# Decoder layer: selective scan, masked cross-attention and routed experts

A Trainium2 kernel in raw Bass, and a series of changes to it. Each change is traced through the code, then its result is given.

The kernel runs three blocks in turn over 2048 tokens: a selective scan, a masked cross-attention over 1601 context rows, and a 16-way expert layer. The residual stays in `x_res` throughout. In the attention block `tiles` drives every engine through software-pipelined steps, one 128-token tile per step, with two slots for `sc`, `pr` and `xn2`. The expert block walks four chunks of 512 tokens with 16 items each; the tensor engine forms the products, the scalar engine applies Silu and takes the high parts of `t1`, and the vector engine multiplies and takes its low parts. Order between the engines comes from hand-written semaphores, whose counts inside the loops are functions of the loop index.

## The inputs

The reference program's inputs, by name, type and shape:

~~~text
x: float32 [1, 2048, 256]
ctx_1024: float32 [1, 1601, 256]
mask_BxSxS2_ik1: int32 [1, 2048, 1601]
L0_attn_W_in: float32 [256, 1024]
L0_attn_conv_w: float32 [512, 4]
L0_attn_conv_b: float32 [512]
L0_attn_W_x: float32 [512, 32]
L0_attn_W_dt: float32 [16, 512]
L0_attn_b_dt: float32 [512]
L0_attn_A_log: float32 [512, 16]
L0_attn_D: float32 [512]
L0_attn_W_out: float32 [512, 256]
L0_xattn_Wq: float32 [256, 256]
L0_xattn_bq: float32 [256]
L0_xattn_Wk: float32 [256, 256]
L0_xattn_bk: float32 [256]
L0_xattn_Wv: float32 [256, 256]
L0_xattn_bv: float32 [256]
L0_ffn_router_w: float32 [256, 16]
L0_ffn_router_bias: float32 [16]
L0_ffn_expert_gate_w: float32 [15, 256, 128]
L0_ffn_expert_up_w: float32 [15, 256, 128]
L0_ffn_expert_down_w: float32 [15, 128, 256]
L0_ffn_conv_w: float32 [128, 256, 3]
L0_ffn_shared_up_w: float32 [256, 128]
L0_ffn_shared_down_w: float32 [128, 256]
~~~

## The kernel

This version passes the check below. Parts that the changes do not touch are left out, as marked.

~~~python
import concourse.bass as bass
from concourse import mybir
from contextlib import ExitStack
F32 = mybir.dt.float32
F32R = mybir.dt.float32r
I32 = mybir.dt.int32
U32 = mybir.dt.uint32
ALU = mybir.AluOpType
ACT = mybir.ActivationFunctionType
AXX = mybir.AxisListType.X
ds = bass.ds
P = 128
BANK = 512
SEQ = 2048
DM = 256
KE = DM // P
NT = SEQ // P
EPS = 1e-5
DI = 512
KM = DI // P
NS = 16
NTAP = 4
HALF = SEQ // 2
HT = HALF // P
CH = BANK
CHT = CH // P
QC = P // 32
NG = NS // QC
TILES = KM * NG * QC
SK = 1601
KC = (SK + P - 1) // P
SKP = KC * P
SKE = SK + SK % 2
NEG = -1.0e10
SCALE = 1.0 / 16.0
NE = 16
NX = NE - 1
FI = 128
KS = 3
NCH = SEQ // BANK
def plain(dve, spare, n):
    dve.memset(spare[:, n:n + 1], 0.0)
def chain(eng, sem, base):
    n = [0]
    def link(ins):
        n[0] += 1
        ins.then_inc(sem, 1)
        eng.wait_ge(sem, base + n[0])
    return link, n
def scan_block(nc, x, w, x_res, ident, power, spare, ps):
    LINKS = 30
    ALINKS = 8
    with ExitStack() as ctx:
        def sb(name, shape, dt=F32, stack=ctx):
            return stack.enter_context(nc.sbuf_tensor(name, shape, dt))
        def sem(name):
            return ctx.enter_context(nc.semaphore(name))
# ... lines 58 to 77 left out
        dt_rep = sb("dt_rep", [P, 2, QC, HALF])
        with ExitStack() as front:
            w_raw = sb("w_raw", [P, KE, 2 * DI], F32, front)
            xn = sb("xn", [P, CHT, DM], F32, front)
# ... lines 82 to 89 left out
            u = sb("u", [P, KM, CH], F32, front)
        with ExitStack() as rings:
            pu = sb("pu", [P, 2, HT, P], F32, rings)
            da = sb("da", [P, 4, HALF], F32, rings)
# ... lines 94 to 119 left out
        proj_ps, x1_done = sem("proj_ps"), sem("x1_done")
        block = ctx.enter_context(nc.Block())
        @block.sync
        def _(sp_):
            xv = x[0].rearrange("(n p) d -> p n d", p=P)
            sp_.dma_start(x_res[:, 0:CHT, :], xv[:, 0:CHT, :]).then_inc(x_in, 16)
            sp_.dma_start(w_raw[:, :, :], w["W_in"].rearrange("(k p) n -> p k n", p=P)).then_inc(s_win, 16)
            sp_.dma_start(conv_w[:, :, :], w["conv_w"].rearrange("(m p) k -> p m k", p=P)).then_inc(s_small, 16)
            sp_.dma_start(conv_b[:, :], w["conv_b"].rearrange("(m p) -> p m", p=P), allow_slow_non_contiguous=True).then_inc(s_small, 16)
            sp_.dma_start(d_skip[:, :], w["D"].rearrange("(m p) -> p m", p=P), allow_slow_non_contiguous=True).then_inc(s_small, 16)
            sp_.dma_start(w_x[:, :, :], w["W_x"].rearrange("(m p) n -> p m n", p=P)).then_inc(s_small, 16)
            sp_.dma_start(w_out[:, :, :], w["W_out"].rearrange("(m p) n -> p m n", p=P)).then_inc(s_small, 16)
            for q in range(QC):
                sp_.dma_start(a_log[32 * q:32 * q + 32, :, :],
                              w["A_log"].rearrange("(b p) n -> p b n", p=32)).then_inc(s_alog, 16)
            sp_.wait_ge(s_zero, 1)
            sp_.dma_start(w_dt[0:NS, :], w["W_dt"]).then_inc(s_small, 16)
            sp_.dma_start(w_dt[32:33, :], w["b_dt"].rearrange("(a n) -> a n", a=1)).then_inc(s_small, 16)
            sp_.dma_start(x_res[:, CHT:, :], xv[:, CHT:, :]).then_inc(x_rest, 16)
            with sp_.Fori(0, 2) as H:
                sp_.wait_ge(dt_ready, 2 * H + 2)
                for B in range(KM):
                    sp_.wait_ge(rep_used[B % 2], 2 * H + B // 2)
                    for j in range(QC):
                        for q in range(QC):
                            sp_.dma_start(dt_rep[32 * q:32 * q + 32, B % 2, j, :],
                                          dt[32 * j:32 * j + 32, B, :]).then_inc(rep_in[B % 2], 16)
# ... lines 147 to 172 left out
        def _(act):
            act.wait_ge(s_alog, 16 * QC)
            act.activation(a_log[:, :, :], a_log[:, :, :], ACT.Exp).then_inc(a_exp, 1)
            with act.Fori(0, 2) as H:
                link, n = chain(act, act_link, H * ALINKS)
                for c in range(2):
# ... lines 179 to 230 left out
        def _(dve):
# ... lines 232 to 251 left out
            with dve.Fori(0, 2) as H:
                link, n = chain(dve, dve_link, H * LINKS)
                for c in range(2):
                    q = 2 * H + c
                    cols = slice(c * CH, (c + 1) * CH)
                    if c == 0:
                        dve.wait_ge(x_in, 16)
                    else:
                        dve.wait_ge(x_rest, 16)
                    dve.wait_ge(xnT_ps, q)
                    for t in range(CHT):
                        last = dve.bn_stats(stats[:, t, :], x_res[:, ds(q * CHT + t, 1), :])
                    link(last)
                    plain(dve, spare, 0)
                    for t in range(CHT):
                        last = dve.bn_aggr(mv[:, t, :], stats[:, t, :])
                    last.then_inc(mv_ready, 1)
                    dve.wait_ge(rstd_ready, q + 1)
                    for t in range(CHT):
                        last = dve.tensor_scalar(xn[:, t, :], x_res[:, ds(q * CHT + t, 1), :].rearrange("p a d -> p (a d)"),
                                                 mv[:, t, 0:1], rstd[:, t:t + 1], ALU.subtract, ALU.mult)
                    last.then_inc(xn_ready, 1)
                    for k in range(KE):
                        dve.wait_ge(hi_ready, 2 * q + k + 1)
                        dve.tensor_tensor(xnT_lo[:, k, :], psT[:, k, :], xnT_hi[:, k, :].bitcast(F32),
                                          ALU.subtract).then_inc(lo_ready, 1)
# ... lines 278 to 310 left out
                gate(KM - 1)
                for t in range(HT):
                    dve.wait_ge(proj_ps, HT * H + t + 1)
                    row = x_res[:, ds(H * HT + t, 1), :].rearrange("p a d -> p (a d)")
                    dve.tensor_tensor(row, psM[:, t % 2, 0:DM], row, ALU.add).then_inc(x1_done, 1)
                assert n[0] == LINKS, n
        @block.tensor
        def _(pe):
            pe.wait_ge(ident_ok, 1)
            pe.wait_ge(w_ready, 2)
            pe.wait_ge(consts_ready, 1)
            pe.wait_ge(s_small, 16 * 7)
            with pe.Fori(0, 2) as H:
                for c in range(2):
                    q = 2 * H + c
                    pe.wait_ge(x1_done, HT * H)
                    pe.wait_ge(xn_ready, q + 1)
                    pe.wait_ge(lo_ready, 2 * q)
                    for t in range(CHT):
                        for k in range(KE):
                            last = pe.transpose(psT[:, k, t * P:(t + 1) * P], xn[:, t, k * P:(k + 1) * P], ident[:, :])
                    last.then_inc(xnT_ps, 1)
                    pe.wait_ge(lo_ready, 2 * q + 2)
                    for m in range(2 * KM):
                        pe.wait_ge(mm_evac, 10 * q + max(m - 1, 0))
# ... lines 336 to 393 left out
def attention_block(nc, ctx_in, mask, w, x_res, xn3, x3_hi, x3_lo, ident, spare, ps):
    GRP = [(g * 4, min(g * 4 + 4, KC)) for g in range((KC + 3) // 4)]
    NGRP = len(GRP)
    SPLIT = [(0, 2 * BANK), (2 * BANK, SK)]
    KCOL = [(a * P, min(b * P, SKP)) for a, b in GRP]
    SCOL = [(n * BANK, min((n + 1) * BANK, SKE)) for n in range(NGRP)]
    with ExitStack() as ctx:
        def sb(name, shape, dt=F32, stack=ctx):
            return stack.enter_context(nc.sbuf_tensor(name, shape, dt))
        def sem(name):
            return ctx.enter_context(nc.semaphore(name))
# ... lines 405 to 411 left out
        q_hi, q_lo = sb("q_hi", [P, 2, KE, P], F32R), sb("q_lo", [P, 2, KE, P], F32R)
        stats = sb("attn_stats", [P, NT, 6])
        mv = sb("attn_mv", [P, NT, 2])
        xn2 = sb("xn2", [P, 2, DM])
        xn3s = sb("xn3s", [P, 2, DM])
        stats3, mv3s, rstd3s = sb("stats3", [P, 2, 6]), sb("mv3s", [P, 2, 2]), sb("rstd3s", [P, 2])
        rstd = sb("attn_rstd", [P, NT])
        eps = sb("eps3", [P, 1])
        powers = sb("attn_powers", [P, NT])
        mx, nb, rs, rinv = sb("mx", [P, 2]), sb("nb", [P, 2]), sb("rs", [P, 2]), sb("rinv", [P, 2])
        mask_sb = sb("mask_sb", [P, 2, SK], I32)
        with ExitStack() as prep:
            c_raw = sb("c_raw", [P, KC, DM], F32, prep)
            c_hi, c_lo = sb("c_hi", [P, KE, SKP], F32R, prep), sb("c_lo", [P, KE, SKP], F32R, prep)
            wk_hi, wk_lo = sb("wk_hi", [P, KE, DM], F32R, prep), sb("wk_lo", [P, KE, DM], F32R, prep)
            wv_hi, wv_lo = sb("wv_hi", [P, KE, DM], F32R, prep), sb("wv_lo", [P, KE, DM], F32R, prep)
        with ExitStack() as rings:
            sc = sb("sc", [P, 2, SK], F32, rings)
            pr = sb("pr", [P, 2, SKP], F32, rings)
# ... lines 431 to 447 left out
        MASK_LINKS, X2_LINKS = 2, 3
        wq_items = [(bank[0].rearrange("p (k n) -> p k n", k=KE), wqT[:, :, :], None, None)]
        wkv_items = [(bank[n].rearrange("p (k n) -> p k n", k=KE), hi[:, :, :], lo[:, :, :], None)
                     for n, (hi, lo) in ((1, (wk_hi, wk_lo)), (2, (wv_hi, wv_lo)))]
        ctx_items = [(bank[(3 + n) % 8][:, 0:b - a], c_hi[:, k, a:b], c_lo[:, k, a:b], None)
                     for n, (k, (a, b)) in enumerate([(k, ab) for k in range(KE) for ab in KCOL])]
        k_items = [(bank[(3 + n) % 8][:, 0:b - a], k_hi[:, m, a:b], k_lo[:, m, a:b], bk[:, m:m + 1])
                   for n, (m, (a, b)) in enumerate([(m, ab) for m in range(KE) for ab in KCOL])]
        v_items = [(bank[(3 + n) % 8][:, 0:DM], v_hi[:, c, :], v_lo[:, c, :], None) for n in range(KC) for c in [n]]
        items = wq_items + wkv_items + ctx_items + k_items + v_items
        block = ctx.enter_context(nc.Block())
        def tiles(eng, step):
            for i in (-2, -1, 0, 1):
                step(i, i // 2, i % 2)
            with eng.Fori(0, (NT - 4) // 2) as I:
                for p in range(2):
                    step(2 * I + 2 + p, I + 1, p)
            for i in range(NT - 2, NT + 2):
                step(i, i // 2, i % 2)
        def on(i, d, lo=0, hi=NT):
            return not isinstance(i, int) or lo <= i + d < hi
        @block.sync
        def _(sp_):
            sp_.wait_ge(c_zero, 1)
            sp_.dma_start(c_raw[:, 0:KC - 1, :], ctx_in[0, 0:(KC - 1) * P, :].rearrange("(n p) d -> p n d", p=P)).then_inc(c_in, 16)
            sp_.dma_start(c_raw[0:SK - (KC - 1) * P, KC - 1, :], ctx_in[0, (KC - 1) * P:, :]).then_inc(c_in, 16)
            for n, name in enumerate(("Wq", "Wk", "Wv")):
                sp_.dma_start(w_raw[:, n, :, :], w[name].rearrange("(k p) e -> p k e", p=P)).then_inc(w_in, 16)
            for t, name in ((bq, "bq"), (bk, "bk")):
                sp_.dma_start(t[:, :], w[name].rearrange("(k p) -> p k", p=P), allow_slow_non_contiguous=True).then_inc(b_in, 16)
            sp_.dma_start(bv[:, :], w["bv"].rearrange("(a n) -> a n", a=1).to_broadcast([P, DM])).then_inc(b_in, 16)
            def step(i, n, par):
                if on(i, 0):
                    if not isinstance(i, int) or i >= 2:
                        sp_.wait_ge(masked, 2 * (i - 1))
                    sp_.dma_start(mask_sb[:, par, :], mask[0, ds(i * P, P), :]).then_inc(mask_in[par], 16)
            tiles(sp_, step)
        @block.gpsimd
        def _(pool):
            pool.memset(c_raw[:, KC - 1, :], 0.0).then_inc(c_zero, 1)
            pool.memset(eps[:, :], EPS)
            pool.memset(powers[:, :], -0.5).then_inc(ve2, 1)
            pool.wait_ge(mv2, 1)
            pool.tensor_scalar(rstd[:, :], mv[:, :, 1], EPS, None, ALU.add).then_inc(ve2, 1)
            pool.wait_ge(ve2, 2)
            pool.tensor_tensor(rstd[:, :], rstd[:, :], powers[:, :], ALU.pow).then_inc(rstd2, 1)
            pool.wait_ge(b_in, 48)
            pool.wait_ge(prep_lo, len(items) - 1)
            pool.wait_ge(prep_ps, len(items))
            for par in range(2):
                pool.memset(pr[:, par, SK:], 0.0).then_inc(pad_zero, 1)
            def step(i, n, par):
                if on(i, 0):
                    if not isinstance(i, int) or i >= 1:
                        pool.wait_ge(exp_done, i)
                    pool.wait_ge(xn2_ready, i + 1)
                    row = x_res[:, ds(i, 1), :].rearrange("p a d -> p (a d)")
                    pool.tensor_tensor(row, row, bv[:, :], ALU.add).then_inc(bv_added, 1)
                if on(i, 1):
                    pool.memset(sc[:, 1 - par, :], NEG / SCALE).then_inc(filled, 1)
                if on(i, -1):
                    pool.wait_ge(mv3, i)
                    pool.tensor_tensor(rstd3s[:, 1 - par:2 - par], mv3s[:, 1 - par, 1:2], eps[:, :], ALU.add).then_inc(ve3, 1)
                    pool.wait_ge(ve3, i)
                    pool.tensor_tensor(rstd3s[:, 1 - par:2 - par], rstd3s[:, 1 - par:2 - par], powers[:, 0:1], ALU.pow).then_inc(rstd3, 1)
            tiles(pool, step)
        @block.scalar
        def _(act):
            act.wait_ge(b_in, 48)
            for n, (src, hi, lo, bias) in enumerate(items):
                act.wait_ge(prep_ps, n + 1)
                if bias is None:
                    act.activation(hi, src, ACT.Copy).then_inc(prep_hi, 1)
                else:
                    act.activation(hi, src, ACT.Identity, bias=bias).then_inc(prep_hi, 1)
            def step(i, n, par):
                if on(i, -1):
                    if not isinstance(i, int) or i >= 3:
                        act.wait_ge(pv_ps, i - 2)
                    for g, (a, b) in enumerate(GRP):
                        act.wait_ge(pt_ps, NGRP * (i - 1) + g + 1)
                        act.activation(p_hi[:, 1 - par, a:b, :], psP[g % 2][:, 0:(b - a) * P], ACT.Copy).then_inc(pthi_ready, 1)
                if on(i, -2):
                    act.wait_ge(xn3_ready, 3 * (i - 1))
                    act.activation(xn3[:, ds(i - 2, 1), :].rearrange("p a d -> p (a d)"), xn3s[:, par, :],
                                   ACT.Copy).then_inc(xn3_kept, 1)
                    act.wait_ge(x3_ps, i - 1)
                    act.activation(x3_hi[:, :, ds((i - 2) * P + KS - 1, P)], psA[:, 0:KE * P].rearrange("p (k n) -> p k n", k=KE),
                                   ACT.Copy).then_inc(x3hi_ready, 1)
                if on(i, 1):
                    act.wait_ge(xq_ps, i + 2)
                    act.activation(xqT[:, :, :], psA[:, 0:KE * P].rearrange("p (k n) -> p k n", k=KE), ACT.Copy).then_inc(xq_ready, 1)
                    act.wait_ge(q_ps, i + 2)
                    if not isinstance(i, int) or i >= 1:
                        act.wait_ge(scores_ps, 2 * i)
                    for m in range(KE):
                        act.activation(q_hi[:, 1 - par, m, :], psA[:, (KE + m) * P:(KE + m + 1) * P], ACT.Identity,
                                       bias=bq[:, m:m + 1]).then_inc(qhi_ready, 1)
                if on(i, 0):
                    act.wait_ge(nb_ready, i + 1)
                    if isinstance(i, int) and i < 2:
                        act.wait_ge(pad_zero, 2)
                    else:
                        act.wait_ge(pt_ps, NGRP * (i - 1))
                    act.activation(pr[:, par, 0:SK], sc[:, par, :], ACT.Exp, bias=nb[:, par:par + 1], scale=SCALE,
                                   accum_out=rs[:, par:par + 1]).then_inc(exp_done, 1)
            tiles(act, step)
        @block.vector
        def _(dve):
            for t in range(NT):
                last = dve.bn_stats(stats[:, t, :], x_res[:, t, :])
            last.then_inc(dve_link, 1)
            dve.wait_ge(dve_link, 1)
            for t in range(NT):
                last = dve.bn_aggr(mv[:, t, :], stats[:, t, :])
            last.then_inc(mv2, 1)
# ... lines 564 to 567 left out
            for n, (src, hi, lo, bias) in enumerate(items):
# ... lines 569 to 571 left out
                if bias is None:
                    dve.tensor_tensor(lo, src, hi.bitcast(F32), ALU.subtract).then_inc(prep_lo, 1)
                else:
                    dve.scalar_tensor_tensor(lo, src, bias, hi.bitcast(F32), ALU.add, ALU.subtract).then_inc(prep_lo, 1)
                done += 1
            def step(i, n, par):
                if on(i, -1):
                    if not isinstance(i, int) or i >= 3:
                        dve.wait_ge(pv_ps, i - 2)
                    for g, (a, b) in enumerate(GRP):
                        dve.wait_ge(pthi_ready, NGRP * (i - 1) + g + 1)
                        dve.tensor_tensor(p_lo[:, 1 - par, a:b, :], psP[g % 2][:, 0:(b - a) * P],
                                          p_hi[:, 1 - par, a:b, :].bitcast(F32), ALU.subtract).then_inc(ptlo_ready, 1)
                if on(i, -2):
                    dve.wait_ge(x3hi_ready, i - 1)
                    cols = ds((i - 2) * P + KS - 1, P)
                    dve.tensor_tensor(x3_lo[:, :, cols], psA[:, 0:KE * P].rearrange("p (k n) -> p k n", k=KE),
                                      x3_hi[:, :, cols].bitcast(F32), ALU.subtract).then_inc(x3lo_ready, 1)
                if on(i, 0):
                    dve.wait_ge(filled, i + 1)
                    dve.wait_ge(mask_in[par], 16 * (n + 1))
                    for s, (a, b) in enumerate(SPLIT):
                        dve.wait_ge(scores_ps, 2 * i + s + 1)
                        plain(dve, spare, 1 + s)
                        dve.copy_predicated(sc[:, par, a:b], mask_sb[:, par, a:b], psS[:, a:b]).then_inc(masked, 1)
                    dve.wait_ge(masked, 2 * i + 2)
                    dve.reduce_max(mx[:, par:par + 1], sc[:, par, :], AXX).then_inc(dve_link, 1)
                    dve.wait_ge(dve_link, i + 2)
                    dve.tensor_scalar(nb[:, par:par + 1], mx[:, par:par + 1], -SCALE, None, ALU.mult).then_inc(nb_ready, 1)
                if on(i, 1):
                    dve.wait_ge(qhi_ready, KE * (i + 2))
                    for m in range(KE):
                        dve.scalar_tensor_tensor(q_lo[:, 1 - par, m, :], psA[:, (KE + m) * P:(KE + m + 1) * P], bq[:, m:m + 1],
                                                 q_hi[:, 1 - par, m, :].bitcast(F32), ALU.add, ALU.subtract).then_inc(qlo_ready, 1)
                if on(i, -1):
                    o = 1 - par
                    row = x_res[:, ds(i - 1, 1), :].rearrange("p a d -> p (a d)")
                    dve.wait_ge(exp_done, i)
                    dve.reciprocal(rinv[:, o:o + 1], rs[:, o:o + 1]).then_inc(x2_link, 1)
                    dve.wait_ge(x2_link, 3 * i - 2)
                    dve.wait_ge(pv_ps, i)
                    dve.wait_ge(bv_added, i)
                    dve.scalar_tensor_tensor(row, psO[:, 0:DM], rinv[:, o:o + 1], row, ALU.mult, ALU.add).then_inc(x2_ready, 1)
                    dve.wait_ge(x2_ready, i)
                    plain(dve, spare, 3)
                    dve.bn_stats(stats3[:, o, :], row).then_inc(x2_link, 1)
                    dve.wait_ge(x2_link, 3 * i - 1)
                    plain(dve, spare, 4)
                    dve.bn_aggr(mv3s[:, o, :], stats3[:, o, :]).then_inc(mv3, 1)
                    dve.wait_ge(mv3, i)
                    dve.wait_ge(rstd3, i)
                    if not isinstance(i, int) or i >= 3:
                        dve.wait_ge(x3_ps, i - 2)
                        dve.wait_ge(xn3_kept, i - 2)
                    dve.tensor_scalar(xn3s[:, o, :], row, mv3s[:, o, 0:1], rstd3s[:, o:o + 1],
                                      ALU.subtract, ALU.mult).then_inc(x2_link, 1)
                if on(i, 2):
                    if not isinstance(i, int) or i >= 0:
                        dve.wait_ge(xq_ps, i + 1)
                    dve.tensor_scalar(xn2[:, par, :], x_res[:, ds(i + 2, 1), :].rearrange("p a d -> p (a d)"),
                                      mv[:, ds(i + 2, 1), 0:1].rearrange("p a d -> p (a d)"), rstd[:, ds(i + 2, 1)],
                                      ALU.subtract, ALU.mult).then_inc(xn2_ready, 1)
            x2_link = xn3_ready
            tiles(dve, step)
        @block.tensor
        def _(pe):
# ... lines 638 to 682 left out
            pe.wait_ge(prep_lo, len(items) - 1)
            def step(i, n, par):
                if on(i, -1):
                    pe.wait_ge(exp_done, i)
                    for g, (a, b) in enumerate(GRP):
                        if not isinstance(i, int) or i > 1 or g > 1:
                            pe.wait_ge(ptlo_ready, NGRP * (i - 1) + g - 1)
                        for c in range(a, b):
                            last = pe.transpose(psP[g % 2][:, (c - a) * P:(c - a + 1) * P],
                                                pr[:, 1 - par, c * P:(c + 1) * P], ident[:, :])
                        last.then_inc(pt_ps, 1)
                if on(i, -2):
                    pe.wait_ge(xn3_ready, 3 * (i - 1))
                    if on(i, 0):
                        pe.wait_ge(qlo_ready, KE * (i + 1))
                    if not isinstance(i, int) or i >= 3:
                        pe.wait_ge(x3lo_ready, i - 2)
                    for k in range(KE):
                        last = pe.transpose(psA[:, k * P:(k + 1) * P], xn3s[:, par, k * P:(k + 1) * P], ident[:, :])
                    last.then_inc(x3_ps, 1)
                if on(i, 1):
                    if not isinstance(i, int) or i >= 2:
                        pe.wait_ge(x3lo_ready, i - 1)
                    if not isinstance(i, int) or i >= 0:
                        pe.wait_ge(qlo_ready, KE * (i + 1))
                    pe.wait_ge(xn2_ready, i + 2)
                    for k in range(KE):
                        last = pe.transpose(psA[:, k * P:(k + 1) * P], xn2[:, 1 - par, k * P:(k + 1) * P], ident[:, :])
                    last.then_inc(xq_ps, 1)
                if on(i, 0):
                    pe.wait_ge(qlo_ready, KE * (i + 1))
                    for s, (a, b) in enumerate(SCOL):
                        if s % 2 == 0 and (not isinstance(i, int) or i >= 1):
                            pe.wait_ge(masked, 2 * (i - 1) + s // 2 + 1)
                        for k in range(KE):
                            last = products(psS[:, a:b], (q_hi[:, par, k, :], q_lo[:, par, k, :]),
                                            (k_hi[:, k, a:b], k_lo[:, k, a:b]), k == 0, k == KE - 1)
                        if s % 2 == 1:
                            last.then_inc(scores_ps, 1)
                if on(i, 1):
                    pe.wait_ge(xq_ready, i + 2)
                    for m in range(KE):
                        for k in range(KE):
                            last = pe.matmul(psA[:, (KE + m) * P:(KE + m + 1) * P], wqT[:, k, m * P:(m + 1) * P], xqT[:, k, :],
                                             start=(k == 0), stop=(k == KE - 1))
                    last.then_inc(q_ps, 1)
                if on(i, -1):
                    if not isinstance(i, int) or i >= 2:
                        pe.wait_ge(x2_ready, i - 1)
                    for g, (a, b) in enumerate(GRP):
                        pe.wait_ge(ptlo_ready, NGRP * (i - 1) + g + 1)
                        for c in range(a, b):
                            last = products(psO[:, 0:DM], (p_hi[:, 1 - par, c, :], p_lo[:, 1 - par, c, :]),
                                            (v_hi[:, c, :], v_lo[:, c, :]), c == 0, c == KC - 1)
                    last.then_inc(pv_ps, 1)
            tiles(pe, step)
def expert_block(nc, w, x_res, xn3, x3_hi, x3_lo, ident, ps, out):
    WE = 2 * KE * FI + DM
    RING = 3
    ITEMS = NE
    with ExitStack() as ctx:
        def sb(name, shape, dt=F32, stack=ctx):
            return stack.enter_context(nc.sbuf_tensor(name, shape, dt))
        def sem(name):
            return ctx.enter_context(nc.semaphore(name))
# ... lines 748 to 754 left out
        r_w, r_b = sb("r_w", [P, KE, NE]), sb("r_b", [P, NE])
        lg = sb("lg", [P, NT, NE])
        top, top_at = sb("top", [P, NT, 8]), sb("top_at", [P, NT, 8], U32)
        at_f, ids = sb("at_f", [P, NT, 2]), sb("ids", [P, NE])
        ex = sb("ex", [P, NT, NE])
        sm, pp, den = sb("sm", [P, NT]), sb("pp", [P, 2, NT]), sb("den", [P, NT])
        cmb, cmb_hi = sb("cmb", [P, NT, 2 * NE]), sb("cmb_hi", [P, NT, NE], F32R)
        cT = sb("cT", [2 * NE, SEQ], F32R)
        row = sb("row", [2 * NE, NE, P], F32R)
        oT = sb("oT", [P, KE, BANK])
        with ExitStack() as early:
            cv_raw = sb("cv_raw", [P, DM, KS], F32, early)
        o_sb = sb("o_sb", [P, 2, 2, DM])
# ... lines 768 to 776 left out
        route_link = sem("route_link")
        gate_ps, up_ps, c_ps, sg_ready, t1_ready, t2_ready = (sem("gate_ps"), sem("up_ps"), sem("c_ps"), sem("sg_ready"),
                                                              sem("t1_ready"), sem("t2_ready"))
        hhi_ready, h_ready, down_done = sem("hhi_ready"), sem("h_ready"), sem("down_done")
        oT_ready, oB_ps, o_ready = sem("oT_ready"), sem("oB_ps"), sem("o_ready")
        stored = [sem(f"stored{i}") for i in range(2)]
        block = ctx.enter_context(nc.Block())
        @block.sync
        def _(sp_):
# ... lines 786 to 801 left out
            sp_.dma_start(cv_raw[:, :, :], w["conv_w"]).then_inc(cv_in, 16)
            with sp_.Fori(1, NX // RING) as E:
                for slot in range(RING):
                    sp_.wait_ge(w_ready, RING * E + slot - RING + 1)
                    load(RING * E + slot, slot)
            with sp_.Fori(0, NCH) as c:
                for t in range(2):
                    sp_.wait_ge(o_ready, 2 * c + t + 1)
# ... lines 810 to 814 left out
        def _(pool):
            pool.iota(ids[:, :], pattern=[[1, NE]], base=0, channel_multiplier=0,
                      allow_small_or_imprecise_dtypes=True).then_inc(ids_made, 1)
            pool.memset(row[:, :, :].bitcast(F32), 0.0).then_inc(row_made, 1)
            for n in range(2):
                pool.wait_ge(row_made, n + 1)
                pool.affine_select(out=row[:, :, :], in_=row[:, :, :].bitcast(F32), compare_op=ALU.not_equal, fill=1.0, base=-NE * n,
                                   pattern=[[-1, NE], [0, P]], channel_multiplier=1).then_inc(row_made, 1)
            with pool.Fori(0, NX // RING) as E:
                for slot in range(RING):
                    e = RING * E + slot
                    pool.wait_ge(w_in[slot], 48 * (E + 1))
                    hi = w_hi[:, ds(e, 1), :].rearrange("p a n -> p (a n)")
                    lo = w_lo[:, ds(e, 1), :].rearrange("p a n -> p (a n)")
                    pool.wait_ge(whi_ready, e + 1)
                    pool.tensor_tensor(lo, w_raw[:, slot, :], hi.bitcast(F32), ALU.subtract).then_inc(w_ready, 1)
        @block.scalar
        def _(act):
            act.wait_ge(lg_max, 1)
            act.activation(ex[:, :, :], ex[:, :, :], ACT.Exp).then_inc(lg_exp, 1)
            act.activation(pp[:, 1, :], pp[:, 1, :], ACT.Exp).then_inc(lg_exp, 1)
            act.wait_ge(cT_ps, 1)
            act.activation(cT[:, :], ps[0:2 * NE, 4 * BANK:8 * BANK], ACT.Copy).then_inc(cT_ready, 1)
            def hi_part(c, e):
                i = c * ITEMS + e
                act.wait_ge(t2_ready, i + 1)
                act.wait_ge(down_done, i - 1 if e >= 2 else c * ITEMS)
                act.activation(h_hi[:, e % 2, :], t1[:, e % 2, :], ACT.Copy).then_inc(hhi_ready, 1)
            with act.Fori(0, NCH) as c:
                for e in range(ITEMS):
                    i = c * ITEMS + e
                    s = e % 2
                    act.wait_ge(gate_ps, i + 1)
                    if e >= 2:
                        act.wait_ge(t1_ready, i - 1)
                    else:
                        act.wait_ge(t1_ready, c * ITEMS)
                    act.activation(sg[:, s, :], psG[s], ACT.Silu).then_inc(sg_ready, 1)
                    if e >= 1:
                        hi_part(c, e - 1)
                hi_part(c, ITEMS - 1)
                act.wait_ge(down_done, (c + 1) * ITEMS)
                act.wait_ge(oB_ps, 2 * c)
                act.activation(oT[:, :, :], ps[:, 6 * BANK:8 * BANK], ACT.Copy).then_inc(oT_ready, 1)
        @block.vector
        def _(dve):
            def routed_hi(e, slot, n):
                dve.wait_ge(w_in[slot], n)
                dve.tensor_copy(w_hi[:, ds(e, 1), :].rearrange("p a n -> p (a n)"), w_raw[:, slot, :]).then_inc(whi_ready, 1)
            for e in range(RING):
                routed_hi(e, e, 48)
            dve.wait_ge(lg_ps, 1)
            dve.wait_ge(r_in, 32)
            link, n = chain(dve, route_link, 0)
            link(dve.tensor_tensor(lg[:, :, :], bank[4][:, 0:NT * NE].rearrange("p (t e) -> p t e", t=NT),
                                   r_b[:, :].unsqueeze(1).to_broadcast([P, NT, NE]), ALU.add))
            for t in range(NT):
                last = dve.max(top[:, t, :], lg[:, t, :])
            link(last)
            dve.tensor_tensor(ex[:, :, :], lg[:, :, :], top[:, :, 0:1].to_broadcast([P, NT, NE]), ALU.subtract)
            dve.tensor_tensor(pp[:, 1, :], top[:, :, 1], top[:, :, 0], ALU.subtract).then_inc(lg_max, 1)
            for t in range(NT):
                last = dve.max_index(top_at[:, t, :], top[:, t, :], lg[:, t, :])
            link(last)
# ... lines 879 to 884 left out
            link(dve.reciprocal(den[:, :], den[:, :]))
            link(dve.tensor_tensor(pp[:, :, :], pp[:, :, :], den[:, :].unsqueeze(1).to_broadcast([P, 2, NT]), ALU.mult))
            dve.wait_ge(ids_made, 1)
            idb = ids[:, :].unsqueeze(1).to_broadcast([P, NT, NE])
            for n2, dst in ((0, cmb[:, :, 0:NE]), (1, ex[:, :, :])):
                link(dve.tensor_tensor(dst, idb, at_f[:, :, n2:n2 + 1].to_broadcast([P, NT, NE]), ALU.is_equal))
                link(dve.tensor_tensor(dst, dst, pp[:, n2, :].unsqueeze(2).to_broadcast([P, NT, NE]), ALU.mult))
            link(dve.tensor_tensor(cmb[:, :, 0:NE], cmb[:, :, 0:NE], ex[:, :, :], ALU.add))
            for t in range(NT):
                dve.scalar_tensor_tensor(x_res[:, t, :], xn3[:, t, :], cmb[:, t, NX:NE], x_res[:, t, :], ALU.mult, ALU.add)
            link(dve.tensor_copy(cmb_hi[:, :, :], cmb[:, :, 0:NE]))
            link(dve.tensor_tensor(cmb[:, :, NE:], cmb[:, :, 0:NE], cmb_hi[:, :, :].bitcast(F32), ALU.subtract))
            dve.tensor_copy(cmb[:, :, 0:NE], cmb_hi[:, :, :].bitcast(F32)).then_inc(cmb_ready, 1)
            with dve.Fori(1, NX // RING) as E:
                for slot in range(RING):
                    routed_hi(RING * E + slot, slot, 48 * (E + 1))
# ... lines 901 to 905 left out
                src = bank[2 + k][:, 0:KS * P].rearrange("p (t n) -> p t n", t=KS)
                dve.wait_ge(cv_ps, k + 1)
                dve.tensor_copy(cv_hi[:, :, k, :], src).then_inc(cv_split, 1)
                dve.wait_ge(cv_split, 2 * k + 1)
                dve.tensor_tensor(cv_lo[:, :, k, :], src, cv_hi[:, :, k, :].bitcast(F32), ALU.subtract).then_inc(cv_split, 1)
            with dve.Fori(0, NCH) as c:
                for e in range(ITEMS + 1):
                    if e < ITEMS:
                        i = c * ITEMS + e
                        s = e % 2
                        dve.wait_ge(up_ps, i + 1)
                        dve.wait_ge(sg_ready, i + 1)
                        dve.wait_ge(h_ready, i - 1 if e >= 2 else c * ITEMS)
                        dve.tensor_tensor(t1[:, s, :], sg[:, s, :], psU[s], ALU.mult).then_inc(t1_ready, 1)
                        dve.wait_ge(t1_ready, i + 1)
                        if e < NX:
                            dve.wait_ge(c_ps, c * NX + e + 1)
                            dve.tensor_tensor(t1[:, s, :], t1[:, s, :], psC[s], ALU.mult).then_inc(t2_ready, 1)
                        else:
                            dve.sem_inc(t2_ready, 1)
                    if e >= 1:
                        i = c * ITEMS + e - 1
                        s = (e - 1) % 2
                        dve.wait_ge(hhi_ready, i + 1)
                        dve.tensor_tensor(h_lo[:, s, :], t1[:, s, :], h_hi[:, s, :].bitcast(F32), ALU.subtract).then_inc(h_ready, 1)
                for t in range(2):
                    dve.wait_ge(oB_ps, 2 * c + t + 1)
                    dve.wait_ge(stored[t], 16 * c)
                    dve.tensor_tensor(o_sb[:, t, :, :], psC[t].rearrange("p (n d) -> p n d", n=2),
                                      x_res[:, ds(CHT * c + 2 * t, 2), :], ALU.add).then_inc(o_ready, 1)
        @block.tensor
        def _(pe):
# ... lines 938 to 943 left out
            pe.wait_ge(r_in, 32)
            for t in range(NT):
                cols = slice(KS - 1 + t * P, KS - 1 + (t + 1) * P)
                for n, (k, part) in enumerate([(k, part) for k in range(KE) for part in x3]):
# ... lines 948 to 955 left out
            pe.wait_ge(cmb_ready, 1)
            for t in range(NT):
                last = pe.transpose(ps[0:2 * NE, 4 * BANK + t * P:4 * BANK + (t + 1) * P], cmb[:, t, :], ident[:, :])
            last.then_inc(cT_ps, 1)
# ... lines 960 to 962 left out
            pe.wait_ge(sh_split, 2)
            with pe.Fori(0, NCH) as c:
                def cols(shift=KS - 1):
                    return ds(c * BANK + shift, BANK)
                def down(e):
                    i = c * ITEMS + e
                    pe.wait_ge(h_ready, i + 1)
                    if e == 0:
                        pe.wait_ge(oT_ready, c)
                    for m in range(KE):
                        sl = slice(2 * KE * FI + m * P, 2 * KE * FI + (m + 1) * P)
                        wd = ((w_hi[:, e, sl], w_lo[:, e, sl]) if e < NX else
                              (sh_hi[:, KE * FI + m * P:KE * FI + (m + 1) * P], sh_lo[:, KE * FI + m * P:KE * FI + (m + 1) * P]))
                        last = products(psO[m], [(wd, (h_hi[:, e % 2, :], h_lo[:, e % 2, :]))], e == 0, e == ITEMS - 1)
                    last.then_inc(down_done, 1)
                for e in range(ITEMS):
                    i = c * ITEMS + e
                    s = e % 2
                    mov = [(x3_hi[:, k, cols()], x3_lo[:, k, cols()]) for k in range(KE)]
                    if e < NX:
                        pe.wait_ge(w_ready, e + 1)
                        gate, up = ([(tuple(x[:, e, (o + k) * FI:(o + k + 1) * FI] for x in (w_hi, w_lo)), mov[k])
                                     for k in range(KE)] for o in (0, KE))
                    else:
                        gate = [(tuple(x[:, tap, k, :] for x in (cv_hi, cv_lo)), (x3_hi[:, k, cols(tap)], x3_lo[:, k, cols(tap)]))
                                for tap in range(KS) for k in range(KE)]
                        up = [(tuple(x[:, k * FI:(k + 1) * FI] for x in (sh_hi, sh_lo)), mov[k]) for k in range(KE)]
                    pe.wait_ge(sg_ready, i - 1 if e >= 2 else c * ITEMS)
                    products(psG[s], gate, True, True).then_inc(gate_ps, 1)
                    pe.wait_ge(t2_ready, i - 1 if e >= 2 else c * ITEMS)
                    if e < 2:
                        pe.wait_ge(o_ready, 2 * c)
# ... lines 995 to 997 left out
                    if e >= 1:
                        down(e - 1)
                down(ITEMS - 1)
                pe.wait_ge(oT_ready, c + 1)
                pe.wait_ge(t2_ready, c * ITEMS + ITEMS)
                for t in range(2):
                    for r in range(2):
                        for k in range(KE):
                            last = pe.transpose(psC[t][:, r * DM + k * P:r * DM + (k + 1) * P],
                                                oT[:, k, (2 * t + r) * P:(2 * t + r + 1) * P], ident[:, :])
                    last.then_inc(oB_ps, 1)
def decoder_layer(nc, ins, out):
    with ExitStack() as keep:
        x_res = keep.enter_context(nc.sbuf_tensor("x_res", [P, NT, DM], F32))
        ident = keep.enter_context(nc.sbuf_tensor("ident", [P, P], F32))
        power = keep.enter_context(nc.sbuf_tensor("power", [P, CHT], F32))
        spare = keep.enter_context(nc.sbuf_tensor("spare", [P, 5], F32))
        ps = keep.enter_context(nc.psum_tensor("ps", [P, 8 * BANK], F32))
        def part(prefix):
            return {k[len(prefix):]: v for k, v in ins.items() if k.startswith(prefix)}
        scan_block(nc, ins["x"], part("L0_attn_"), x_res, ident, power, spare, ps)
        x3_hi = keep.enter_context(nc.sbuf_tensor("x3_hi", [P, KE, KS - 1 + SEQ], F32R))
        x3_lo = keep.enter_context(nc.sbuf_tensor("x3_lo", [P, KE, KS - 1 + SEQ], F32R))
        with nc.sbuf_tensor("xn3", [P, NT, DM], F32) as xn3:
            attention_block(nc, ins["ctx_1024"], ins["mask_BxSxS2_ik1"], part("L0_xattn_"), x_res, xn3, x3_hi, x3_lo,
                            ident, spare, ps)
        expert_block(nc, part("L0_ffn_"), x_res, xn3, x3_hi, x3_lo, ident, ps, out)
def kernel(**inputs):
    import numpy as _np
    import concourse.bacc as _bacc
    from concourse import mybir as _mybir
    from concourse.bass_utils import run_bass_kernel_spmd as _run
    nc = _bacc.Bacc("TRN2", target_bir_lowering=False, num_devices=1)
    arrays, ins = {}, {}
    for name, value in inputs.items():
        a = _np.ascontiguousarray(value)
        arrays[f"in_{name}_dram"] = a
        ins[name] = nc.dram_tensor(f"in_{name}_dram", a.shape, _mybir.dt.from_np(a.dtype), kind="ExternalInput").ap()
    out = nc.dram_tensor("out_0_dram", (1, SEQ, DM), F32, kind="ExternalOutput").ap()
# ... lines 1037 to 1040 left out
~~~

## The check

Each version is built for the chip and then run in the instruction-level simulator with its race detector on. The run must end, and the outputs must be finite and agree with the reference within bounds. A version can fail by a data race (a PSUM bank conflict among them), a semaphore race, a deadlock, NaN or inf, wrong values, a read of memory that it has not written, or a refusal by the build. The simulator fills memory that was never written with NaN and refuses most reads of bytes that still belong to an earlier tile.

## Change 1, to the kernel above

~~~diff
--- before.py
+++ after.py
@@ -38,8 +38,8 @@
 FI = 128
 KS = 3
 NCH = SEQ // BANK
-def plain(dve, spare, n):
-    dve.memset(spare[:, n:n + 1], 0.0)
+def plain(dve, spare):
+    dve.memset(spare[:, 0:1], 0.0)
 def chain(eng, sem, base):
     n = [0]
     def link(ins):
@@ -262,7 +262,7 @@
                     for t in range(CHT):
                         last = dve.bn_stats(stats[:, t, :], x_res[:, ds(q * CHT + t, 1), :])
                     link(last)
-                    plain(dve, spare, 0)
+                    plain(dve, spare)
                     for t in range(CHT):
                         last = dve.bn_aggr(mv[:, t, :], stats[:, t, :])
                     last.then_inc(mv_ready, 1)
@@ -592,7 +592,7 @@
                     dve.wait_ge(mask_in[par], 16 * (n + 1))
                     for s, (a, b) in enumerate(SPLIT):
                         dve.wait_ge(scores_ps, 2 * i + s + 1)
-                        plain(dve, spare, 1 + s)
+                        plain(dve, spare)
                         dve.copy_predicated(sc[:, par, a:b], mask_sb[:, par, a:b], psS[:, a:b]).then_inc(masked, 1)
                     dve.wait_ge(masked, 2 * i + 2)
                     dve.reduce_max(mx[:, par:par + 1], sc[:, par, :], AXX).then_inc(dve_link, 1)
@@ -613,10 +613,10 @@
                     dve.wait_ge(bv_added, i)
                     dve.scalar_tensor_tensor(row, psO[:, 0:DM], rinv[:, o:o + 1], row, ALU.mult, ALU.add).then_inc(x2_ready, 1)
                     dve.wait_ge(x2_ready, i)
-                    plain(dve, spare, 3)
+                    plain(dve, spare)
                     dve.bn_stats(stats3[:, o, :], row).then_inc(x2_link, 1)
                     dve.wait_ge(x2_link, 3 * i - 1)
-                    plain(dve, spare, 4)
+                    plain(dve, spare)
                     dve.bn_aggr(mv3s[:, o, :], stats3[:, o, :]).then_inc(mv3, 1)
                     dve.wait_ge(mv3, i)
                     dve.wait_ge(rstd3, i)
@@ -1011,7 +1011,7 @@
         x_res = keep.enter_context(nc.sbuf_tensor("x_res", [P, NT, DM], F32))
         ident = keep.enter_context(nc.sbuf_tensor("ident", [P, P], F32))
         power = keep.enter_context(nc.sbuf_tensor("power", [P, CHT], F32))
-        spare = keep.enter_context(nc.sbuf_tensor("spare", [P, 5], F32))
+        spare = keep.enter_context(nc.sbuf_tensor("spare", [P, 1], F32))
         ps = keep.enter_context(nc.psum_tensor("ps", [P, 8 * BANK], F32))
         def part(prefix):
             return {k[len(prefix):]: v for k, v in ins.items() if k.startswith(prefix)}
~~~

The change makes every `plain` call clear `spare[:, 0:1]` instead of a column of its own, and shrinks `spare` from five columns to one. Two things are to be checked: whether the two memsets of `spare[:, 0:1]` in the `SPLIT` loop are ordered against each other, and whether the memsets before `bn_stats` and `bn_aggr` on `stats3` are each ordered after the previous write of that column.

In the `SPLIT` loop the vector engine issues `plain` and then `copy_predicated`, twice per step. The memset carries no increment. `copy_predicated` raises `masked`, but the vector engine waits for that only after the loop, at `dve.wait_ge(masked, 2 * i + 2)`. The only wait between the two memsets is the one on `scores_ps`. At step 0 the tensor engine skips its own `masked` wait. The newest vector result it has awaited is `xn2_ready` at 2, from the `xn2` write issued just before the first memset. So `scores_ps` at 2 does not cover that memset.

Before `bn_stats` stands `dve.wait_ge(x2_ready, i)`, on an instruction issued after the loop's memsets. Before `bn_aggr` stands `x2_link` at 3i - 1, raised by `bn_stats`. The Trainium skill page "PSUM — Partial Sum Buffer" gives VectorE a strict FIFO queue with increments on completion, so both hold. They begin at step 1.

Step 0 therefore writes `spare[:, 0:1]` twice without order, a data race. Both writes store 0.0, so a chip would hold the same value; only the check's rule is broken.

Verdict: it fails with a data race.

Result: the version failed with a data race.

~~~text
RaceCondition: Single-core race (core 0)
WRITE(spare) without proper synchronization with prior op WRITE(spare) which is DVE instruction #375, but this WRITE is only synchronized with DVE instructions through #374.
Prior Instruction I-3554 : DVE Memset wait:S[scores_ps]>=1 out=[dt.float32@spare_set:[[1, 128], [1, 1]]] mode=Const constant=0 
Current Instruction I-3557 : DVE Memset wait:S[scores_ps]>=2 out=[dt.float32@spare_set:[[1, 128], [1, 1]]] mode=Const constant=0 
~~~

## Change 2, to the kernel above

~~~diff
--- before.py
+++ after.py
@@ -847,8 +847,6 @@
                     act.wait_ge(gate_ps, i + 1)
                     if e >= 2:
                         act.wait_ge(t1_ready, i - 1)
-                    else:
-                        act.wait_ge(t1_ready, c * ITEMS)
                     act.activation(sg[:, s, :], psG[s], ACT.Silu).then_inc(sg_ready, 1)
                     if e >= 1:
                         hi_part(c, e - 1)
~~~

The change removes the scalar engine's wait on `t1_ready` before it writes `sg` for the first two experts of each chunk. Two things are to be checked: whether the vector engine's reads of both `sg` slots in the previous chunk are complete before those writes, and whether the `t2_ready` count that `hi_part` awaits for the last expert implies that expert's `t1` product is complete.

The `sg` slots have one printed reader, the vector product `dve.tensor_tensor(t1[:, s, :], sg[:, s, :], psU[s], ALU.mult)`, which raises `t1_ready`. Before chunk c, the last reads are those of experts 14 (slot 0) and 15 (slot 1) of chunk c - 1. The scalar engine ends that chunk with `hi_part(c, ITEMS - 1)`, which waits for `t2_ready` at 16c, and then waits for `down_done` at 16c. The tensor engine raises the sixteenth `down_done` of that chunk in `down(15)`, after `h_ready` at 16c, and the vector engine issues each `h_lo` behind a wait that follows the product. Both waits precede the new `sg` writes. Chunk 0 has no earlier read.

Expert 15 takes the branch `dve.sem_inc(t2_ready, 1)`. The Trainium skill page "PSUM — Partial Sum Buffer" says that an increment made by the sequencer alone can fire while earlier engine work is still in flight. Here it follows `dve.wait_ge(t1_ready, i + 1)`, with i + 1 = 16c. Chunk c's products still need `sg_ready` at 16c + 1, so that count means all 16c products have finished, both slots included.

Verdict: it passes the check.

Result: the version passed the check.

## Change 3, to the kernel above

~~~diff
--- before.py
+++ after.py
@@ -854,7 +854,6 @@
                         hi_part(c, e - 1)
                 hi_part(c, ITEMS - 1)
                 act.wait_ge(down_done, (c + 1) * ITEMS)
-                act.wait_ge(oB_ps, 2 * c)
                 act.activation(oT[:, :, :], ps[:, 6 * BANK:8 * BANK], ACT.Copy).then_inc(oT_ready, 1)
         @block.vector
         def _(dve):
@@ -915,7 +914,8 @@
                         s = e % 2
                         dve.wait_ge(up_ps, i + 1)
                         dve.wait_ge(sg_ready, i + 1)
-                        dve.wait_ge(h_ready, i - 1 if e >= 2 else c * ITEMS)
+                        if e >= 2:
+                            dve.wait_ge(h_ready, i - 1)
                         dve.tensor_tensor(t1[:, s, :], sg[:, s, :], psU[s], ALU.mult).then_inc(t1_ready, 1)
                         dve.wait_ge(t1_ready, i + 1)
                         if e < NX:
~~~

The change drops the scalar engine's `oB_ps` wait before it writes `oT`, and the vector engine's `h_ready` wait before it writes `t1` for each chunk's first two experts. Two things are to be checked: whether the previous chunk's transposes have finished reading `oT` when `down_done` reaches its count, and whether all previous-chunk reads of `t1` are ordered before its first two writes.

`oT` is written by the scalar engine once per chunk and read by the tensor engine's transposes, which raise `oB_ps` twice per chunk. In chunk c the write waits for `down_done` at 16(c + 1). `down` raises it once per item, so that count needs `down(15)` of chunk c. The transposes of chunk c - 1 stand earlier in the tensor queue, and the Trainium skill page "TensorE: Matmul & The Clock Gate" says matmuls, the form a transpose takes, complete in program order. A semaphore path agrees: in chunk c the tensor engine waits for `o_ready` at 2c, which the vector engine raises only after `oB_ps` at 2c.

`t1` is read by the in-place `psC` product, by `hi_part` after that product's `t2_ready`, and by the `h_lo` subtraction. The vector engine waits for `hhi_ready` at 16c before the last `h_lo` of chunk c - 1, so the scalar reads are done. For its own reads, the first product of chunk c waits for `sg_ready` at 16c + 1. The scalar engine raises that after `down_done` at 16c, and `down(15)` waited for `h_ready` at 16c. Every old read precedes both new writes.

Verdict: it passes the check.

Result: the version passed the check.

## Change 4, to the kernel above

~~~diff
--- before.py
+++ after.py
@@ -38,8 +38,8 @@
 FI = 128
 KS = 3
 NCH = SEQ // BANK
-def plain(dve, spare, n):
-    dve.memset(spare[:, n:n + 1], 0.0)
+def plain(dve, spare):
+    dve.memset(spare[:, 0:1], 0.0)
 def chain(eng, sem, base):
     n = [0]
     def link(ins):
@@ -262,7 +262,7 @@
                     for t in range(CHT):
                         last = dve.bn_stats(stats[:, t, :], x_res[:, ds(q * CHT + t, 1), :])
                     link(last)
-                    plain(dve, spare, 0)
+                    plain(dve, spare)
                     for t in range(CHT):
                         last = dve.bn_aggr(mv[:, t, :], stats[:, t, :])
                     last.then_inc(mv_ready, 1)
@@ -592,7 +592,7 @@
                     dve.wait_ge(mask_in[par], 16 * (n + 1))
                     for s, (a, b) in enumerate(SPLIT):
                         dve.wait_ge(scores_ps, 2 * i + s + 1)
-                        plain(dve, spare, 1 + s)
+                        plain(dve, spare)
                         dve.copy_predicated(sc[:, par, a:b], mask_sb[:, par, a:b], psS[:, a:b]).then_inc(masked, 1)
                     dve.wait_ge(masked, 2 * i + 2)
                     dve.reduce_max(mx[:, par:par + 1], sc[:, par, :], AXX).then_inc(dve_link, 1)
@@ -613,10 +613,10 @@
                     dve.wait_ge(bv_added, i)
                     dve.scalar_tensor_tensor(row, psO[:, 0:DM], rinv[:, o:o + 1], row, ALU.mult, ALU.add).then_inc(x2_ready, 1)
                     dve.wait_ge(x2_ready, i)
-                    plain(dve, spare, 3)
+                    plain(dve, spare)
                     dve.bn_stats(stats3[:, o, :], row).then_inc(x2_link, 1)
                     dve.wait_ge(x2_link, 3 * i - 1)
-                    plain(dve, spare, 4)
+                    plain(dve, spare)
                     dve.bn_aggr(mv3s[:, o, :], stats3[:, o, :]).then_inc(mv3, 1)
                     dve.wait_ge(mv3, i)
                     dve.wait_ge(rstd3, i)
~~~

The change makes every `plain` call clear `spare[:, 0:1]` instead of a column of its own, while `spare` keeps its five columns. Two things are to be checked: whether the memset before `bn_aggr` on `mv3s` is ordered before the next write of that column, and whether the second memset in the `SPLIT` loop is ordered after the first.

The memset before `bn_aggr` carries no increment, but `bn_aggr` on `mv3s` follows it and raises `mv3`. Next comes `dve.wait_ge(mv3, i)`, and step i makes the i-th increment, so the count is exact. The vector queue is strict FIFO and the increment fires on completion, so this memset is finished before the next write of column 0, whether that is the next step's `SPLIT` loop or, at step 16, the memset before `bn_stats`.

In the `SPLIT` loop, `s` = 0 and `s` = 1 now clear the same column. Between them stand `copy_predicated`, whose `masked` increment the vector engine awaits only below the loop, and a wait for `scores_ps` at 2i + 2. The tensor engine's `masked` waits in step i reach at most 2i, the previous step's count, and step 0 has none. No path leads from the first memset to the second.

Step 0 is the first to run the loop, so its second write of `spare[:, 0:1]` races with its first. Both store 0.0, so a chip would keep the same value; the check's race rule is what breaks.

Verdict: it fails with a data race.

Result: the version failed with a data race.

~~~text
RaceCondition: Single-core race (core 0)
WRITE(spare) without proper synchronization with prior op WRITE(spare) which is DVE instruction #375, but this WRITE is only synchronized with DVE instructions through #374.
Prior Instruction I-3554 : DVE Memset wait:S[scores_ps]>=1 out=[dt.float32@spare_set:[[5, 128], [1, 1]]] mode=Const constant=0 
Current Instruction I-3557 : DVE Memset wait:S[scores_ps]>=2 out=[dt.float32@spare_set:[[5, 128], [1, 1]]] mode=Const constant=0 
~~~
